# A change to a kernel

A Trainium2 kernel in raw Bass. Each change is traced through the code before it is run; then its result is given, and at the end why.

## The inputs

From the reference program:

~~~python
kernel_name = 'mk_macaron_d1_jaxref_r8_d968ab'
_drawn_inputs = setup_inputs
def setup_inputs(seed: int=0):
    np.random.seed(seed)
    _w = jnp.asarray
    def _L0_attn_setup():
        import jax, jax.numpy as jnp
        import numpy as np
        D_MODEL = 128
        N_HEADS = 4
        N_KV_HEADS = 2
        HEAD_DIM = D_MODEL // N_HEADS
        N_REP = N_HEADS // N_KV_HEADS
        EPS_RMS = 1e-06
        EPS_NORM = 1e-12
        def _rmsnorm(x, w):
            var = jnp.mean(jnp.square(x), axis=-1, keepdims=True)
            return x * jax.lax.rsqrt(var + EPS_RMS) * w
        def _l2norm(x):
            n = jnp.sqrt(jnp.sum(jnp.square(x), axis=-1, keepdims=True))
            return x / jnp.maximum(n, EPS_NORM)
        key = jax.random.key(seed)
        ks = jax.random.split(key, 8)
        B, L = (2, 512)
        s = 0.02
        return {'x': jax.random.normal(ks[0], (B, L, D_MODEL), dtype=jnp.float32), 'norm_w': jnp.ones((D_MODEL,), dtype=jnp.float32), 'Wq': jax.random.normal(ks[1], (D_MODEL, N_HEADS * HEAD_DIM), dtype=jnp.float32) * s, 'Wk': jax.random.normal(ks[2], (D_MODEL, N_KV_HEADS * HEAD_DIM), dtype=jnp.float32) * s, 'Wv': jax.random.normal(ks[3], (D_MODEL, N_KV_HEADS * HEAD_DIM), dtype=jnp.float32) * s, 'Wo': jax.random.normal(ks[4], (N_HEADS * HEAD_DIM, D_MODEL), dtype=jnp.float32) * s, 'gate': jnp.asarray(0.1, dtype=jnp.float32), 'log_temperature': jnp.asarray(np.log(10.0), dtype=jnp.float32)}
    _L0_attn_in = _L0_attn_setup()
    def _L0_ffn_setup():
        import jax, jax.numpy as jnp
        import numpy as np
        DIM = 128
        HIDDEN = 384
        SCALE = 1.0 / 127.0
        def _dequant(w_int, dtype):
            return w_int.astype(dtype) * jnp.asarray(SCALE, dtype)
        key = jax.random.key(seed)
        k_x, k_g, k_u, k_d = jax.random.split(key, 4)
        x = jax.random.normal(k_x, (4, 256, DIM), dtype=jnp.float32)
        w_gate = jax.random.randint(k_g, (HIDDEN, DIM), -127, 128, dtype=jnp.int32)
        w_up = jax.random.randint(k_u, (HIDDEN, DIM), -127, 128, dtype=jnp.int32)
        w_down = jax.random.randint(k_d, (DIM, HIDDEN), -127, 128, dtype=jnp.int32)
        return {'x': x, 'w_gate': w_gate, 'w_up': w_up, 'w_down': w_down}
    _L0_ffn_in = _L0_ffn_setup()
    _d = {'L0_attn_x': _L0_attn_in['x'], 'L0_attn_norm_w': _L0_attn_in['norm_w'], 'L0_attn_Wq': _L0_attn_in['Wq'], 'L0_attn_Wk': _L0_attn_in['Wk'], 'L0_attn_Wv': _L0_attn_in['Wv'], 'L0_attn_Wo': _L0_attn_in['Wo'], 'L0_attn_gate': _L0_attn_in['gate'], 'L0_attn_log_temperature': _L0_attn_in['log_temperature'], 'L0_ffn_w_gate': _L0_ffn_in['w_gate'], 'L0_ffn_w_up': _L0_ffn_in['w_up'], 'L0_ffn_w_down': _L0_ffn_in['w_down']}
    _x0 = _d['L0_attn_x']
    _d['L0_attn_x'] = jax.random.normal(jax.random.fold_in(jax.random.key(seed), 1), (8, 1024, 128), dtype=_x0.dtype)
    del _x0
    return _d
def setup_inputs(seed=0):
    import zlib
    import numpy as np
    out = dict(_drawn_inputs(seed))
    spreads = {'L0_attn_norm_w': (1.0, 0.6)}
    factors = {'L0_attn_Wq': 64.0, 'L0_attn_Wk': 64.0, 'L0_attn_Wv': 64.0, 'L0_attn_Wo': 64.0}
    for name, (base, spread) in spreads.items():
        noise = np.random.default_rng([zlib.crc32(name.encode()), seed]).standard_normal(out[name].shape)
        drawn = base * np.exp(spread * noise) if base else spread * noise
        out[name] = jnp.asarray(drawn.astype(out[name].dtype))
    for name, factor in factors.items():
        out[name] = (out[name] * factor).astype(out[name].dtype)
    return out
~~~

## The kernel

This version passes the check below. Parts that the changes do not touch are left out, as marked.

~~~python
import concourse.bass as bass
from concourse import mybir
from contextlib import ExitStack
dt = mybir.dt
ALU = mybir.AluOpType
ACT = mybir.ActivationFunctionType
AXX = mybir.AxisListType.X
def macaron_kernel(nc, x, norm_w, wq, wk, wv, wo, gate, log_temp, w_gate, w_up, w_down, out):
    f32, f16, bf16, i32 = dt.float32, dt.float16, dt.bfloat16, dt.int32
    P = 128
    B, L, D = x.shape
    HID = w_gate.shape[0]
    NJ = HID // P
    DQ, DK = wq.shape[1], wk.shape[1]
    HD = 32
    NH, NKV = DQ // HD, DK // HD
    NQK = NH + NKV
    TPC = 4
    CH = TPC * P
    NT = B * L // P
    NC = NT // TPC
    TPB = L // P
    QCS = L // CH
    LN_EPS, RMS_EPS, L2_MIN = 1e-5, 1e-6, 1e-12
    QSCALE = 64.0
    HOT = 32.0
# ... lines 27 to 30 left out
    with ctx:
        def sb(name, shape, d=f32):
            return ctx.enter_context(nc.sbuf_tensor(name, shape, d))
        def sem(name):
            return ctx.enter_context(nc.semaphore(name))
        X = sb("X", [P, NT, D])
        ident16 = sb("ident16", [P, P], f16)
        ident32 = sb("ident32", [P, P])
        causal = sb("causal", [P, P], bf16)
# ... lines 40 to 49 left out
        QKVO = sb("QKVO", [P, 2, DQ + 2 * DK + D], f16)
        NQKV = DQ + 2 * DK
# ... lines 52 to 59 left out
        hotflag = sb("hotflag", [1, 1], i32)
# ... lines 61 to 64 left out
        k_exp = sb("k_exp", [P, 1])
# ... lines 66 to 77 left out
        HL = [sb(f"HL{i}", [P, NJ, CH], f16) for i in range(2)]
        AMV = [sb(f"AMV{i}", [P, TPC, 2]) for i in range(2)]
        AN = [sb(f"AN{i}", [P, TPC, P]) for i in range(2)]
        AS = [sb(f"AS{i}", [P, 2, TPC, P], f16) for i in range(2)]
        rv = [sb(f"rv{i}", [P, TPC]) for i in range(2)]
        RMS = [sb(f"RMS{i}", [P, TPC]) for i in range(2)]
# ... lines 84 to 91 stand in the diff
        KT = [sb(f"KT{i}", [P, NKV, L], f16) for i in range(2)]
        V = [sb(f"V{i}", [P, TPB, NQKV]) for i in range(2)]
        PT = [sb(f"PT{i}", [P, NH, CH]) for i in range(2)]
        PVS = sb("PVS", [P, 2, CH])
        RD = sb("RD", [P, CH])
# ... lines 97 to 100 left out
        OH = sb("OH", [P, CH], f16)
        OL = sb("OL", [P, CH], f16)
        bank = [ctx.enter_context(nc.psum_tensor(f"bank{i}", [P, 2, CH], f32)) for i in range(4)]
        GU = bank[0:NJ]
        XP = bank[3][:, 0, :].bitcast(f16).rearrange("p (s n) -> p s n", s=2)
        DN = bank[3][:, 1, :].rearrange("p (t d) -> p t d", t=TPC)
# ... lines 107 to 112 stand in the diff
        (s_w, s_wo_in, s_one, s_wready, s_wprep, s_wt, s_wpe, s_kact, s_const) = [sem("s_" + n) for n in (
            "w", "wo_in", "one", "wready", "wprep", "wt", "wpe", "kact", "const")]
        (s_stat, s_rstd, s_xn, s_xh, s_xp, s_xt, s_gu, s_silu, s_h, s_hh, s_hl, s_dn,
         s_res, s_out) = [sem("s_" + n) for n in (
# ... lines 117 to 125 stand in the diff
                step(i, i)
            with eng.Fori(0, (n - head - tail) // 2) as it:
                for u in range(2):
# ... lines 129 to 131 left out
        def pipeline(eng, ops, early=(), after={}):
            lo, hi = min(o for o, _ in ops), max(o for o, _ in ops)
            first = 2 - lo
            first += (NC - hi - first) % 2
            def step(k, c):
                for off, op in ops:
                    if 0 <= k + off < NC and (op, k + off) not in early:
# ... lines 139 to 144 stand in the diff
            for i in range(NC - hi, NC - lo):
                step(i, i)
                if i in after:
                    after[i]()
# ... lines 149 to 155 left out
        def ffn_x_lo(e, k, c, ph, parity):
            if k % 2 != parity:
                return
            e.wait_ge(s_xh, c + NC * ph + 1)
            e.tensor_tensor(XS[k % 2][:, 1, :, :], XN[k % 2][:, :, :], XS[k % 2][:, 0, :, :],
                            ALU.subtract).then_inc(s_xl[k % 2], 2)
        def ffn_dve(e, ph, when, after={}):
            def stats(k, c):
                if ph == 0:
                    e.wait_ge(s_xin[k % 2], (c - k % 2) * 8 + 16)
                g = c + NC * ph
                if k >= 1 or ph:
                    e.wait_ge(s_stat, 2 * g)
                for t in range(TPC):
                    i = e.bn_stats(bns[:, t, :], tile(c, t))
                i.then_inc(s_stat, 1)
            def sums_there(k, c):
                e.wait_ge(s_stat, 2 * (c + NC * ph) + 1)
# ... lines 174 to 177 left out
            def normalise(k, c):
# ... lines 179 to 186 left out
            def hidden(k, c, j):
                n = (c + NC * ph) * NJ + j
                e.wait_ge(s_silu, n + 1)
                if k >= 1 or ph:
                    e.wait_ge(s_hh, n - NJ + 1)
                    e.wait_ge(s_hl, n - NJ + 1)
                e.scalar_tensor_tensor(H[j][:, :], SG[j][:, :], k_isilu[:, 0:1], GU[j][:, 1, :],
                                       ALU.mult, ALU.mult).then_inc(s_h, 1)
            def residual(k, c):
                e.wait_ge(s_dn, c + NC * ph + 1)
                e.scalar_tensor_tensor(tiles(c), DN, k_ffn[:, 0:1], tiles(c),
                                       ALU.mult, ALU.add).then_inc(s_res, 1)
            def x_lo(k, c):
                ffn_x_lo(e, k, c, ph, 1)
            stages = (stats, sums_there, aggregate)
            if ph:
                early = [[(op, c) for c in range(2) for op in stages] + [(normalise, 0)] +
                         [(op, 2) for op in stages] + [(normalise, 1)]]
            else:
                early = [[(op, 0) for op in stages] + [(normalise, 0)], [(op, 1) for op in stages]]
# ... lines 207 to 210 left out
            early = sum(early, [])
# ... lines 212 to 216 left out
        def ffn_pool(e, ph, when, after={}):
            def rstd(k, c):
                g = c + NC * ph
                e.wait_ge(s_stat, 2 * g + 2)
                if k >= 2 or ph:
                    e.wait_ge(s_xn, g - 1)
                e.tensor_tensor(RS[k % 2][:, :], MV[k % 2][:, :, 1], eps_ln[:, :], ALU.add)\
                    .then_inc(s_rstd, 1)
                e.wait_ge(s_rstd, 2 * g + 1)
                e.tensor_tensor(RS[k % 2][:, :], RS[k % 2][:, :], nhalf[:, 0:TPC], ALU.pow)\
                    .then_inc(s_rstd, 1)
            def h_lo(k, c, j):
                n = (c + NC * ph) * NJ + j
                e.wait_ge(s_hh, n + 1)
                e.tensor_tensor(HL[k % 2][:, j, :], H[j][:, :], HH[k % 2][:, j, :],
                                ALU.subtract).then_inc(s_hl, 1)
            def x_lo(k, c):
                ffn_x_lo(e, k, c, ph, 0)
            early = [(rstd, 0), (rstd, 1), (x_lo, 0)] if ph else [(rstd, 0), (x_lo, 0), (rstd, 1)]
            if when == 0:
                for op, c in early:
                    op(c, c)
                return
            pipeline(e, [(3, rstd), (2, x_lo)] +
                     [(0, lambda k, c, j=j: h_lo(k, c, j)) for j in range(NJ)], early, after)
        def ffn_act(e, ph, when, after={}):
            def x_hi(k, c):
                g = c + NC * ph
                e.wait_ge(s_xn, g + 1)
                if k >= 2 or ph:
                    e.wait_ge(s_xp, g - 1)
                e.activation(XS[k % 2][:, 0, :, :], XN[k % 2][:, :, :], ACT.Copy).then_inc(s_xh, 1)
            def xt_out(k, c):
                e.wait_ge(s_xp, c + NC * ph + 1)
                e.activation(XT[k % 2][:, :, :], XP, ACT.Copy).then_inc(s_xt, 1)
            def silu(k, c, j):
                n = (c + NC * ph) * NJ + j
                e.wait_ge(s_gu, n + 1)
                if k >= 1 or ph:
                    e.wait_ge(s_h, n - NJ + 1)
                e.activation(SG[j][:, :], GU[j][:, 0, :], ACT.Silu, scale=k_silu[:, 0:1])\
                    .then_inc(s_silu, 1)
            def h_hi(k, c, j):
                n = (c + NC * ph) * NJ + j
                e.wait_ge(s_h, n + 1)
                if j == 0 and (k >= 2 or ph):
# ... lines 263 to 269 stand in the diff
                return
            def op(f, j):
                return lambda k, c: f(k, c, j)
# ... lines 273 to 279 stand in the diff
                if k >= 1 or ph:
                    e.wait_ge(s_xt, g)
                for part in range(2):
                    for t in range(TPC):
                        i = e.transpose(XP[:, part, t * P:(t + 1) * P], XS[k % 2][:, part, t, :],
                                        ident16[:, :])
                i.then_inc(s_xp, 1)
            def gate_up(k, c, j):
                n = (c + NC * ph) * NJ + j
                if j == 0:
                    e.wait_ge(s_xt, c + NC * ph + 1)
                if k >= 1 or ph:
                    e.wait_ge(s_h, n - NJ + 1)
                for w in range(2):
                    passes = [(0, 0), (0, 1)] + [(1, 0)] * low
                    for a, (wp, xp) in enumerate(passes):
                        i = e.matmul(GU[j][:, w, :], WT[:, wp, w * NJ + j, :], XT[k % 2][:, xp, :],
                                     start=a == 0, stop=a == len(passes) - 1)
                i.then_inc(s_gu, 1)
            def down(k, c):
                g = c + NC * ph
                e.wait_ge(s_hl, (g + 1) * NJ)
                if k >= 1 or ph:
                    e.wait_ge(s_res, g)
                for t in range(TPC):
                    passes = [(hp, wp, j) for hp, wp in [(0, 0), (1, 0)] + [(0, 1)] * low
                              for j in range(NJ)]
                    for a, (hp, wp, j) in enumerate(passes):
                        i = e.matmul(DN[:, t, :],
                                     (HH, HL)[hp][k % 2][:, j, t * P:(t + 1) * P],
                                     WT[:, wp, 2 * NJ + j, :], start=a == 0,
                                     stop=a == len(passes) - 1)
                i.then_inc(s_dn, 1)
            early = [(x_t, 0)]
            if when == 0:
                x_t(0, 0)
# ... lines 316 to 322 stand in the diff
        USES = {0: [("x", 0), ("x", 1)], 1: [("qkv", 0, 0), ("qkv", 0, 1)],
                2: [("qkv", 1, 0), ("qkv", 1, 1)], 3: [("wo", 1)],
                7: [("t", 0, 0), ("t", 0, 1)], 8: [("t", 0, 2), ("wo", 0)],
                10: [("t", 1, 0), ("t", 1, 1)], 11: [("t", 1, 2)]}
        MOVED = {0: [], 1: [], 2: USES[0], 3: USES[1], 4: USES[2]}
# ... lines 328 to 333 stand in the diff
        def bank_uses(shift):
            def planned(us):
                return [v for u in us
                        for v in [u] + (row_uses(u[1]) if shift and u[0] == "t" and u[2] == 2 else [])]
# ... lines 338 to 351 left out
            PER = {a_cp: sum(u[0] == "qkv" for u in in_batch),
                   a_free: sum(u[0] != "qkv" for u in in_batch), a_full: len(in_batch)}
            def at_batch(s, k, b, v):
                return v if k is None or isinstance(b, int) else v + (b - k) * PER[s]
# ... lines 356 to 362 stand in the diff
            return uses_in, await_full, await_read, seq, USE
# ... lines 364 to 370 stand in the diff
                n = width(g)
                q0 = (qc + 1) * CH - n
                G = b * NG + g
                if k * NG + g >= 1:
                    e.wait_ge(a_exp, 2 * G + hp - 1)
                if hp == 0 and i == 0:
                    u = ("u", qc, 1) if shift else ("t", qc, 2)
                    await_read(e, *((k - 1, b - 1) if k else (None, None)), u)
                diag = i >= TPC * qc
                for h in range(2):
                    o = SCORES[hp][:, h, 0:n]
                    i_ = e.matmul(o, KT[k % 2][:, hp, i * P:(i + 1) * P],
                                  QT[k % 2][:, 2 * hp + h, q0:q0 + n], start=True, stop=True)
                if diag:
                    for h in range(2):
                        i_ = e.matmul(SCORES[hp][:, h, 0:P], ident16[:, :], causal[:, :], start=False,
                                      stop=True, skip_group_check=True)
                i_.then_inc(a_s, 1)
            def weigh(k, b, g):
# ... lines 390 to 392 left out
                e.wait_ge(a_exp, 2 * G + 2)
                again = i == 0 and k * QCS + qc >= 1
                if again:
                    e.wait_ge(a_pvc, 2 * (b * QCS + qc) - 1)
# ... lines 397 to 401 left out
                if again:
                    e.wait_ge(a_pvc, 2 * (b * QCS + qc))
                for h in range(NH):
                    i_ = e.matmul(PVD[HD * h:HD * h + HD, 1, CH - n:CH], ones32[:, :],
                                  PT[g % 2][:, h, 0:n], start=i == 0, stop=done,
                                  skip_group_check=True)
                i_.then_inc(a_pv, 1)
# ... lines 409 to 424 stand in the diff
                            i_ = e.transpose(m16[:, (part * TPC + t) * P:(part * TPC + t + 1) * P],
                                             AS[half][:, part, t, :], ident16[:, :])
# ... lines 427 to 436 stand in the diff
                    if u[0] == "t":
                        e.wait_ge(a_lo, rb * 2 + u[1] + 1)
                        e.wait_ge(a_h2, rb * 2 + u[1] + 1)
                    else:
                        e.wait_ge(a_mx, (rb * 2 + u[1] + 1) * 3)
                    for h in range(2):
                        for t in range(TPC):
                            i_ = e.transpose(
                                m16[:, (h * TPC + t) * P:(h * TPC + t + 1) * P],
                                ST[u[1]][:, t, 2 * u[2] + h, :, :].rearrange("p s d -> p (s d)"),
                                ident16[:, :])
                elif u[0] == "m":
                    half, h, t, kb = u[1:]
                    if (h, t, kb) == (0, 0, 0):
# ... lines 451 to 471 stand in the diff
            def step(k, b):
                for g in range(NG):
# ... lines 474 to 480 left out
                    if k == 0 and g == 0:
                        for u in late:
                            use(None, None, u)
# ... lines 484 to 491 stand in the diff
                n = width(g)
                G = b * NG + g
                for hp in range(2):
                    e.wait_ge(a_s, 2 * G + hp + 1)
                    if hp == 0 and k * NG + g >= 2:
                        e.wait_ge(a_pv, G - 1)
                    e.activation(PT[g % 2][:, 2 * hp:2 * hp + 2, 0:n], SCORES[hp][:, :, 0:n], ACT.Exp,
                                 scale=k_exp[:, 0:1]).then_inc(a_exp, 1)
            def x_hi(m, half, k, b):
                e.wait_ge(a_xn, m + 1)
                if m is not half:
                    await_full(e, k, b, ("x", half))
                e.activation(AS[half][:, 0, :, :], AN[half][:, :, :], ACT.Copy).then_inc(a_xh, 1)
            def qkv_out(kk, m, k, b, half):
                for c in range(2):
                    src = await_full(e, k, b, ("qkv", half, c))
                    t0 = half * TPC + 2 * c
                    e.activation(V[kk % 2][:, t0:t0 + 2, :], src.rearrange("p (t n) -> p t n", t=2),
                                 ACT.Copy).then_inc(a_cp, 1)
                await_read(e, k, b, ("qkv", half, 1))
                t0 = half * TPC
                if not (isinstance(m, int) and m < 1):
                    e.wait_ge(a_ss, 2 * m - 1)
                e.activation(SQ[:, :, :], V[kk % 2][:, t0:t0 + TPC, 0:DQ + DK], ACT.Square)\
                    .then_inc(a_sq, 1)
            def stack_hi(m, half):
                e.wait_ge(a_qn, m + 1)
                e.activation(ST[half][:, :, :, 0, :], QN[half][:, :, :, :], ACT.Copy).then_inc(a_hi, 1)
            def o_hi(m):
                e.wait_ge(a_on, m + 1)
                e.activation(OH[:, :], ON[:, :], ACT.Copy).then_inc(a_oh, 1)
            def pv_out(m, G, first=False):
                e.wait_ge(a_pv, G)
                if not first:
                    e.wait_ge(a_on, m)
# ... lines 527 to 536 stand in the diff
            def step(k, b):
                m0 = 2 * (b + 1)
                for g in range(NG):
                    if g == 0 and k >= 1:
                        pv_out(b * 2 - 1, b * NG)
                    if g == G0:
# ... lines 543 to 566 left out
        def att_pool(e, first=None):
            def rstds(m, half):
# ... lines 569 to 571 left out
                e.tensor_tensor(rv[half][:, :], AMV[half][:, :, 1], eps_ln[:, :], ALU.add).then_inc(a_coef, 1)
                e.wait_ge(a_coef, 5 * m + 1)
                e.tensor_tensor(RMS[half][:, :], rv[half][:, :], eps_rms[:, :], ALU.mult).then_inc(a_coef, 1)
# ... lines 575 to 579 left out
                e.tensor_tensor(A1[half][:, :], rv[half][:, :], one[:, :], ALU.add).then_inc(a_coef, 1)
                e.tensor_tensor(B1[half][:, :], rv[half][:, :], AMV[half][:, :, 0], ALU.mult).then_inc(a_coef, 1)
            def x_lo(m, half):
# ... lines 583 to 585 left out
            def norms(m, half):
                e.wait_ge(a_ss, 2 * m + 2)
                if not (isinstance(m, int) and m < 2):
                    e.wait_ge(a_qn, m - 1)
                e.tensor_tensor(R[half][:, :, :], SS[half][:, :, :],
                                nhalf[:, :].rearrange("p (t h) -> p t h", t=TPC), ALU.pow)\
                    .then_inc(a_r, 1)
            def stack_lo(m, half):
                e.wait_ge(a_hi, m + 1)
                e.tensor_tensor(ST[half][:, :, 0:NH, 2, :], QN[half][:, :, 0:NH, :],
                                ST[half][:, :, 0:NH, 0, :], ALU.subtract)
                e.tensor_tensor(ST[half][:, :, NH:NQK, 1, :], QN[half][:, :, NH:NQK, :],
                                ST[half][:, :, NH:NQK, 0, :], ALU.subtract).then_inc(a_lo, 1)
            def o_lo(m):
                e.wait_ge(a_oh, m + 1)
                e.tensor_tensor(OL[:, :], ON[:, :], OH[:, :], ALU.subtract).then_inc(a_ol, 1)
# ... lines 602 to 612 stand in the diff
            def step(k, b):
                m0 = 2 * (b + 1)
                nxt = k + 1 < B
# ... lines 616 to 633 left out
        def att_dve(e, shift, first=None):
            _, await_full, await_read, _, _ = bank_uses(shift)
            def stats(m, c, half):
                if not (isinstance(m, int) and m < 2):
                    e.wait_ge(a_coef, 5 * m - 5)
                if not (isinstance(m, int) and m < 1):
                    e.wait_ge(a_stat, 2 * m)
                for t in range(TPC):
                    i = e.bn_stats(bns[:, t, :], tile(c, t))
                i.then_inc(a_stat, 1)
                e.wait_ge(a_stat, 2 * m + 1)
                e.memset(bridge[:, :], 0.0)
                for t in range(TPC):
                    i = e.bn_aggr(AMV[half][:, t, :], bns[:, t, :])
                i.then_inc(a_stat, 1)
            def normalise(m, c, half):
# ... lines 650 to 656 left out
            def add_norm(m, c, half):
# ... lines 658 to 663 left out
            def xt_out(k, b, half):
                src = await_full(e, k, b, ("x", half))
                e.tensor_copy(XT[half][:, :, :], src.bitcast(f16).rearrange("p (s n) -> p s n", s=2))\
                    .then_inc(a_free, 1)
            def sums(m, half):
                e.wait_ge(a_sq, m + 1)
                if not (isinstance(m, int) and m < 2):
                    e.wait_ge(a_r, m - 1)
                e.tensor_reduce(SS[half][:, :, :], SQ[:, :, :].rearrange("p t (h d) -> p t h d", d=HD),
                                AXX, ALU.add).then_inc(a_ss, 1)
                e.wait_ge(a_ss, 2 * m + 1)
                e.tensor_scalar(SS[half][:, :, :], SS[half][:, :, :], 1.0 / (QSCALE * QSCALE), k_lim[:, 0:1],
                                ALU.mult, ALU.max).then_inc(a_ss, 1)
            def unit(kk, m, half):
                e.wait_ge(a_r, m + 1)
# ... lines 679 to 686 left out
            def stack_hi2(m, half):
# ... lines 688 to 691 left out
                e.tensor_copy(ST[half][:, :, NH:NQK, 2, :], ST[half][:, :, NH:NQK, 0, :]).then_inc(a_h2, 1)
            def t_out(kk, k, b, half, j, u="t"):
                src = await_full(e, k, b, (u, half, j)).bitcast(f16)
# ... lines 695 to 697 left out
                e.tensor_copy(dst, src).then_inc(a_free, 1)
            def transposed(kk, m, k, b, half):
# ... lines 700 to 703 left out
                for _, h, t, kb in [u[1:] for u in row_uses(half) if u[0] == "m"]:
                    src = await_full(e, k, b, ("m", half, h, t, kb))
                    e.tensor_reduce(MX[:, kb, t, h:h + 1], src[:, 0:CH if kb < half else (t + 1) * P],
                                    AXX, ALU.max).then_inc(a_free, 1)
                await_read(e, k, b, ("m", half, NH - 1, TPC - 1, half))
                e.tensor_tensor(MN[:, :, :], MX[:, 0, :, :], MX[:, half, :, :], ALU.max)\
                    .then_inc(a_mx, 1)
                e.wait_ge(a_mx, 3 * m + 1)
                e.tensor_scalar(ST[half][:, :, 0:NH, 3, 0], MN[:, :, :], -1.0, None, ALU.mult)\
                    .then_inc(a_mx, 1)
                e.wait_ge(a_mx, 3 * m + 2)
                e.scalar_tensor_tensor(ST[half][:, :, 0:NH, 3, 1], MN[:, :, :], -1.0,
                                       ST[half][:, :, 0:NH, 3, 0], ALU.mult, ALU.subtract)\
                    .then_inc(a_mx, 1)
                for j in range(2):
                    t_out(kk, k, b, half, j, "u")
            def o_norm(m, first=False):
                e.wait_ge(a_pvc, 2 * m + 2)
                if not first:
                    e.wait_ge(a_ol, m)
                e.reciprocal(RD[:, :], PVS[:, 1, :]).then_inc(a_rd, 1)
                e.wait_ge(a_rd, m + 1)
                e.tensor_tensor(ON[:, :], PVS[:, 0, :], RD[:, :], ALU.mult).then_inc(a_on, 1)
            def wo_out(k, b, u, c):
# ... lines 728 to 747 stand in the diff
                add_norm(2 + half, 2 + half, half)
            def step(k, b):
                m0 = (b + 1) * 2
                nxt = k + 1 < B
# ... lines 752 to 782 left out
                if k + 2 < B:
                    add_norm(m0 + 2, m0 + 2, 0)
                    add_norm(m0 + 3, m0 + 3, 1)
# ... lines 786 to 793 stand in the diff
                att(e, False)
        on_all = [[0, P], [1, 1]]
        @block.sync
        def _(e):
            e.dma_start(X[:, 0:TPC, :], xt[:, 0:TPC, :]).then_inc(s_xin[0], 16)
            e.dma_start(w_int[:, 0:NJ, :], w_gate.rearrange("(j p) d -> p j d", p=P)).then_inc(s_w, 16)
# ... lines 800 to 808 left out
            for c in range(NC):
                e.wait_ge(s_res, NC + c + 1)
                e.dma_start(ot[:, c * TPC:(c + 1) * TPC, :], X[:, c * TPC:(c + 1) * TPC, :])\
                    .then_inc(s_out, 16)
            e.wait_ge(s_out, NC * 16)
        @block.gpsimd
        def _(e):
# ... lines 816 to 826 left out
            e.memset(ST[0][:, :, NH:NQK, 3, 0:2], 1.0)
            e.memset(ST[1][:, :, NH:NQK, 3, 0:2], 1.0)
            for m in (ident16, ident32):
                e.affine_select(out=m[:, :], in_=m[:, :], compare_op=ALU.not_equal, fill=1.0, base=0,
                                pattern=[[-1, P]], channel_multiplier=1)
# ... lines 832 to 840 stand in the diff
        def _(e):
            e.dma_start(qkvo[:, 0:DQ], wq).then_inc(s_wo_in, 16)
            e.dma_start(qkvo[:, DQ:DQ + DK], wk).then_inc(s_wo_in, 16)
            e.dma_start(qkvo[:, DQ + DK:NQKV], wv).then_inc(s_wo_in, 16)
            e.dma_start(qkvo[:, NQKV:], wo).then_inc(s_wo_in, 16)
# ... lines 846 to 849 left out
            e.activation(k_exp[:, :], lt_t[:, :], ACT.Exp).then_inc(s_kact, 1)
            ffn_act(e, 0, 0)
            w16 = WT[:, :, :, :].rearrange("p s j n -> p (s j) n")
            for r in range(3):
                e.wait_ge(s_wpe, 3 + r)
                lo, hi = 8 * r, min(8 * r + 8, 6 * NJ)
# ... lines 856 to 864 stand in the diff
            n = [0]
            def link(i):
                n[0] += 1
                i.then_inc(s_one, 1)
                e.wait_ge(s_one, n[0])
# ... lines 870 to 886 left out
            e.tensor_scalar(m4[:, 3:4], m4[:, 2:3], 2.0, None, ALU.mult).then_inc(s_wprep, 1)
# ... lines 888 to 902 left out
            link(e.tensor_scalar(k_silu[:, :], pw[:, 0:1], 1.0 / 127.0, None, ALU.mult))
            link(e.reciprocal(k_isilu[:, :], k_silu[:, :]))
# ... lines 905 to 910 stand in the diff
            def attention_weights():
                link(e.tensor_scalar(qkvo[:, 0:NQKV], qkvo[:, 0:NQKV], ipw[:, 2:3], None, ALU.mult))
                link(e.tensor_scalar(qkvo[:, NQKV:], qkvo[:, NQKV:], ipw[:, 3:4], None, ALU.mult))
                link(e.tensor_copy(QKVO[:, 0, :], qkvo[:, :]))
                link(e.tensor_tensor(QKVO[:, 1, :], qkvo[:, :], QKVO[:, 0, :], ALU.subtract))
                link(e.tensor_scalar(k_lim[:, :], ipw[:, 2:3], ipw[:, 2:3], None, ALU.mult))
# ... lines 917 to 933 stand in the diff
            e.wait_ge(s_const, 2)
            e.wait_ge(s_wprep, 1)
            e.matmul(bank[0][0:4, 0, 0:P], colmax[:, :], ident32[:, :], is_transpose=True,
# ... lines 937 to 948 left out
            e.matmul(bank[1][0:1, 1, 0:P], lomax[:, :], ident32[:, :], is_transpose=True,
                     start=True, stop=True).then_inc(s_wpe, 1)
            ffn_pe(e, 0, 0, 0)
# ... lines 952 to 968 stand in the diff
    import numpy as _np
    import concourse.bacc as _bacc
    from concourse.bass_utils import run_bass_kernel_spmd as _run
# ... lines 972 to 985 left out
~~~

## The check

Each version is built for the chip and then run in the instruction-level simulator with its race detector on. The run must end, and the outputs must be finite and agree with the reference within bounds. A version can fail by a data race, a semaphore race, a deadlock, NaN or inf, wrong values, a read of memory that it has not written, or a refusal by the build. The simulator fills memory that was never written with NaN and refuses most reads of bytes that still belong to an earlier tile.

## Change 1, to the kernel above

~~~diff
--- before.py
+++ after.py
@@ -84,8 +84,11 @@
         A1 = [sb(f"A1{i}", [P, TPC]) for i in range(2)]
         B1 = [sb(f"B1{i}", [P, TPC]) for i in range(2)]
         SQ = sb("SQ", [P, TPC, NQK * HD])
-        SS = [sb(f"SS{i}", [P, TPC, NQK]) for i in range(2)]
-        R = [sb(f"R{i}", [P, TPC, NQK]) for i in range(2)]
+        SS2 = sb("SS", [P, 2, TPC, NQK])
+        R2 = sb("R", [P, 2, TPC, NQK])
+        RT = sb("RT", [P, 2, TPC, NQK])
+        SS = [SS2[:, i, :, :] for i in range(2)]
+        R = [R2[:, i, :, :] for i in range(2)]
         QN = [sb(f"QN{i}", [P, TPC, NQK, HD]) for i in range(2)]
         ST = [sb(f"ST{i}", [P, TPC, NQK, 4, HD], f16) for i in range(2)]
         QT = [sb(f"QT{i}", [P, NH, L], f16) for i in range(2)]
@@ -107,6 +110,7 @@
         SCORES = bank[0:2]
         PVD = bank[2][:, :, :]
         MB = [bank[3][:, i, :] for i in range(2)]
+        FB = [bank[0][:, i, :] for i in range(2)]
         w_bank = [bank[2][:, 0, :], bank[2][:, 1, :], bank[0][:, 1, :]]
         s_xl = [sem(f"s_xl{i}") for i in range(2)]
         s_xin = [sem(f"s_xin{i}") for i in range(2)]
@@ -117,9 +121,9 @@
             "stat", "rstd", "xn", "xh", "xp", "xt", "gu", "silu", "h", "hh", "hl", "dn",
             "res", "out")]
         (a_stat, a_rstd, a_coef, a_xn, a_y, a_xh, a_xl, a_sq, a_ss, a_r, a_qn, a_hi, a_h2, a_lo, a_full,
-         a_free, a_cp, a_s, a_exp, a_pv, a_pvc, a_rd, a_on, a_oh, a_ol, a_mx) = [sem("a_" + n) for n in (
+         a_free, a_cp, a_s, a_exp, a_pv, a_pvc, a_rd, a_on, a_oh, a_ol, a_mx, a_nr) = [sem("a_" + n) for n in (
             "stat", "rstd", "coef", "xn", "y", "xh", "xl", "sq", "ss", "r", "qn", "hi", "h2", "lo",
-            "full", "free", "cp", "s", "exp", "pv", "pvc", "rd", "on", "oh", "ol", "mx")]
+            "full", "free", "cp", "s", "exp", "pv", "pvc", "rd", "on", "oh", "ol", "mx", "nr")]
         block = ctx.enter_context(nc.Block())
         def drive(eng, step, n, head, tail):
             for i in range(head):
@@ -139,6 +143,8 @@
                         op(k + off, c + off)
             for i in range(-hi, first):
                 step(i, i)
+                if i in after:
+                    after[i]()
             with eng.Fori(0, (NC - hi - first) // 2) as it:
                 for u in range(2):
                     step(first + u, it * 2 + (first + u))
@@ -263,7 +269,7 @@
                     e.wait_ge(s_dn, c + NC * ph - 1)
                 e.activation(HH[k % 2][:, j, :], H[j][:, :], ACT.Copy)\
                     .then_inc(s_hh, 1)
-            early = [(x_hi, 0), (x_hi, 1)] if ph else [(x_hi, 0)]
+            early = [(x_hi, 0), (x_hi, 1), (xt_out, 0)] if ph else [(x_hi, 0)]
             if when == 0:
                 for op, c in early:
                     op(c, c)
@@ -273,7 +279,7 @@
             pipeline(e, [(2, x_hi), (0, op(silu, 1)), (0, op(h_hi, 0)), (0, op(silu, 2)),
                          (0, op(h_hi, 1)), (1, op(silu, 0)), (0, op(h_hi, 2)), (2, xt_out)],
                      early, after)
-        def ffn_pe(e, ph, low, when=1):
+        def ffn_pe(e, ph, low, when=1, after={}):
             def x_t(k, c):
                 g = c + NC * ph
                 e.wait_ge(s_xl[k % 2], g - k % 2 + 2)
@@ -316,7 +322,7 @@
                 return
             pipeline(e, [(1, x_t), (0, lambda k, c: gate_up(k, c, 1)),
                          (0, lambda k, c: gate_up(k, c, 2)), (1, lambda k, c: gate_up(k, c, 0)),
-                         (-1, down)], early)
+                         (-1, down)], early, after)
         groups = [(qc, i) for qc in range(QCS) for i in range(TPC * (qc + 1))]
         NG = len(groups)
         G0 = TPC
@@ -328,6 +334,9 @@
         FIRST = [("x", 0), ("x", 1)] + [("qkv", h, c) for h in range(2) for c in range(2)] + \
                 [("t", 0, j) for j in range(3)]
         LATE = [("t", 1, j) for j in range(3)]
+        EARLY = FIRST[0:6]
+        def slot(n):
+            return FB[n % 2] if n < len(FIRST) else MB[n % 2]
         def row_uses(half):
             return [("m", half, h, t, kb) for h in range(NH) for t in range(TPC)
                     for kb in range(half + 1)] + [("u", half, j) for j in range(2)]
@@ -356,7 +365,7 @@
             def await_full(e, k, b, u):
                 n = USE[k, u][0]
                 e.wait_ge(a_full, at_batch(a_full, k, b, n + 1))
-                return MB[n % 2]
+                return slot(n)
             def await_read(e, k, b, u):
                 n, s, v = USE[k, u]
                 e.wait_ge(s, at_batch(s, k, b, v))
@@ -364,7 +373,7 @@
         def width(g):
             qc, i = groups[g]
             return CH - max(0, i - TPC * qc) * P
-        def att_pe(e, shift):
+        def att_pe(e, shift, early=None):
             uses_in, _, await_read, seq, USE = bank_uses(shift)
             def scores(k, b, g, hp):
                 qc, i = groups[g]
@@ -409,16 +418,18 @@
             def use(k, b, u):
                 rb = 0 if k is None else b + 1 if u[0] != "wo" else b - u[1]
                 n = USE[k, u][0]
-                q = n % 2
+                MBq = slot(n)
                 if n >= 2:
                     pk, pu = seq[n - 2]
                     if k is None or isinstance(b, int):
                         await_read(e, pk, pk, pu)
                     else:
                         await_read(e, pk, b + (pk - k), pu)
-                m16 = MB[q].bitcast(f16)
+                m16 = MBq.bitcast(f16)
                 if u[0] == "x":
                     half = u[1]
+                    if k is None and half == 0:
+                        e.wait_ge(s_h, (NC - 1) * NJ + 1)
                     e.wait_ge(a_xl, rb * 2 + half + 1)
                     for part in range(2):
                         for t in range(TPC):
@@ -427,10 +438,12 @@
                 elif u[0] == "qkv":
                     half = u[1]
                     await_read(e, k, b, ("x", half))
+                    if k is None:
+                        e.wait_ge(s_wready, 2)
                     for t in range(2):
                         tt = 2 * u[2] + t
                         for a, (xp, wp) in enumerate([(0, 0), (1, 0), (0, 1)]):
-                            i_ = e.matmul(MB[q][:, t * NQKV:(t + 1) * NQKV],
+                            i_ = e.matmul(MBq[:, t * NQKV:(t + 1) * NQKV],
                                           XT[half][:, xp, tt * P:(tt + 1) * P],
                                           QKVO[:, wp, 0:NQKV], start=a == 0, stop=a == 2)
                 elif u[0] in "tu":
@@ -451,21 +464,28 @@
                         await_read(e, k, b, ("t", half, 2))
                     kp = 0 if k is None else (k + 1) % 2
                     n_ = CH if kb < half else (t + 1) * P
-                    i_ = e.matmul(MB[q][:, 0:n_], QT[kp][:, h, half * CH + t * P:half * CH + t * P + P],
+                    i_ = e.matmul(MBq[:, 0:n_], QT[kp][:, h, half * CH + t * P:half * CH + t * P + P],
                                   KT[kp][:, h // 2, kb * CH:kb * CH + n_], start=True, stop=True)
                     if kb == half:
-                        i_ = e.matmul(MB[q][:, t * P:(t + 1) * P], causal[:, :], ident16[:, :],
+                        i_ = e.matmul(MBq[:, t * P:(t + 1) * P], causal[:, :], ident16[:, :],
                                       start=False, stop=True, skip_group_check=True)
                 else:
                     e.wait_ge(a_ol, rb * 2 + u[1] + 1)
                     for t in range(TPC):
                         for a, (o_, wp) in enumerate([(OH, 0), (OL, 0), (OH, 1)]):
-                            i_ = e.matmul(MB[q][:, t * P:(t + 1) * P], o_[:, t * P:(t + 1) * P],
+                            i_ = e.matmul(MBq[:, t * P:(t + 1) * P], o_[:, t * P:(t + 1) * P],
                                           QKVO[:, wp, NQKV:], start=a == 0, stop=a == 2)
                 i_.then_inc(a_full, 1)
             first = [u for k, u in seq if k is None and u[:2] not in (("t", 1), ("m", 1), ("u", 1))]
             late = [u for k, u in seq if k is None and u not in first]
-            for u in first:
+            if early is not None:
+                for u in early:
+                    use(None, None, u)
+                return
+            for u in FIRST[len(EARLY):]:
+                use(None, None, u)
+            e.wait_ge(s_res, NC)
+            for u in first[len(FIRST):]:
                 use(None, None, u)
             scores(0, 0, 0, 0)
             scores(0, 0, 0, 1)
@@ -484,8 +504,16 @@
                     for u in uses_in(k, g):
                         use(k, b, u)
             drive(e, step, B, 1, 3)
-            use(B, B, ("wo", 1))
-            await_read(e, B, B, ("wo", 1))
+            for u in (("wo", 1), ("wo", 0)):
+                await_read(e, B - 1, B - 1, u)
+            ffn_pe(e, 1, 0, 0)
+        def last_wo(e):
+            e.wait_ge(a_ol, B * QCS)
+            for t in range(TPC):
+                for a, (o_, wp) in enumerate([(OH, 0), (OL, 0), (OH, 1)]):
+                    i = e.matmul(MB[1][:, t * P:(t + 1) * P], o_[:, t * P:(t + 1) * P],
+                                 QKVO[:, wp, NQKV:], start=a == 0, stop=a == 2)
+            i.then_inc(a_full, 1)
         def att_act(e, shift, first=None):
             _, await_full, await_read, _, _ = bank_uses(shift)
             def exps(k, b, g):
@@ -527,10 +555,11 @@
                 for i in range(2):
                     e.activation(PVS[:, i, :], PVD[:, i, :], ACT.Copy).then_inc(a_pvc, 1)
             if first is not None:
-                x_hi(first[1], first[1], None, None)
+                if first[0] == "x_hi":
+                    x_hi(first[1], first[1], None, None)
+                else:
+                    qkv_out(0, first[1], None, None, first[1])
                 return
-            for half in range(2):
-                qkv_out(0, half, None, None, half)
             stack_hi(0, 0)
             exps(0, 0, 0)
             stack_hi(1, 1)
@@ -602,11 +631,9 @@
             if first is not None:
                 {"rstds": rstds, "x_lo": x_lo}[first[0]](first[1], first[1])
                 return
-            norms(0, 0)
             stack_lo(0, 0)
-            norms(1, 1)
+            stack_lo(1, 1)
             rstds(2, 0)
-            stack_lo(1, 1)
             rstds(3, 1)
             x_lo(2, 0)
             x_lo(3, 1)
@@ -728,20 +755,40 @@
                 src = await_full(e, k, b, u).rearrange("p (t d) -> p t d", t=TPC)
                 e.scalar_tensor_tensor(tiles(c), src, k_wo[:, 0:1], tiles(c), ALU.mult, ALU.add)\
                     .then_inc(a_free, 1)
+            def first_norms():
+                e.wait_ge(a_ss, 4)
+                e.tensor_scalar(R2[:, :, :, :].bitcast(i32), SS2[:, :, :, :].bitcast(i32), -0.5,
+                                float(0x5f3759df), ALU.mult, ALU.add).then_inc(a_nr, 1)
+                for r in range(3):
+                    e.wait_ge(a_nr, 3 * r + 1)
+                    e.scalar_tensor_tensor(RT[:, :, :, :], R2[:, :, :, :], -0.5, SS2[:, :, :, :],
+                                           ALU.mult, ALU.mult).then_inc(a_nr, 1)
+                    e.wait_ge(a_nr, 3 * r + 2)
+                    e.tensor_tensor(RT[:, :, :, :], RT[:, :, :, :], R2[:, :, :, :], ALU.mult)\
+                        .then_inc(a_nr, 1)
+                    e.wait_ge(a_nr, 3 * r + 3)
+                    i = e.scalar_tensor_tensor(R2[:, :, :, :], RT[:, :, :, :], 1.5, R2[:, :, :, :],
+                                               ALU.add, ALU.mult)
+                    i.then_inc(a_nr if r < 2 else a_r, 1 if r < 2 else 2)
             if first is not None:
-                {"stats": stats, "normalise": normalise, "add_norm": add_norm}[first[0]](
-                    first[1], first[1], first[1])
+                if first[0] == "xt_out":
+                    xt_out(None, None, first[1])
+                elif first[0] == "sums":
+                    sums(first[1], first[1])
+                elif first[0] == "norms":
+                    first_norms()
+                else:
+                    {"stats": stats, "normalise": normalise, "add_norm": add_norm}[first[0]](
+                        first[1], first[1], first[1])
                 return
-            for half in range(2):
-                xt_out(None, None, half)
-            sums(0, 0)
-            sums(1, 1)
-            stats(2, 2, 0)
-            stats(3, 3, 1)
             for half in range(2):
                 unit(0, half, half)
                 stack_hi2(half, half)
+            for half in range(2):
                 transposed(0, half, None, None, half)
+                if half == 0:
+                    stats(2, 2, 0)
+                    stats(3, 3, 1)
             for half in range(2):
                 normalise(2 + half, 2 + half, half)
             for half in range(2):
@@ -786,8 +833,7 @@
             drive(e, step, B, 1, 3)
             o_norm(B * 2 - 1)
             wo_out(B, B, ("wo", 1), B * 2 - 1)
-        def by_heat(e, att):
-            hot = e.value_load(hotflag[0:1, 0:1], min_val=0, max_val=1)
+        def by_heat(e, hot, att):
             with e.If(hot > 0):
                 att(e, True)
             with e.Else():
@@ -832,9 +878,8 @@
             e.affine_select(out=causal[:, :], in_=causal[:, :], compare_op=ALU.is_ge, fill=MASKED,
                             base=0, pattern=[[1, P]], channel_multiplier=-1).then_inc(s_const, 1)
             ffn_pool(e, 0, 0)
-            ffn_pool(e, 0, 1, {NC - 3: lambda: att_pool(e, ("rstds", 0)),
-                               NC - 2: lambda: att_pool(e, ("rstds", 1)),
-                               NC - 1: lambda: [att_pool(e, ("x_lo", h)) for h in range(2)]})
+            ffn_pool(e, 0, 1, {NC - 3: lambda: [att_pool(e, ("rstds", h)) for h in range(2)],
+                               NC - 2: lambda: [att_pool(e, ("x_lo", h)) for h in range(2)]})
             att_pool(e)
             ffn_pool(e, 1, 1)
         @block.scalar
@@ -856,9 +901,11 @@
                 src = w_bank[r].bitcast(f16).rearrange("p (j n) -> p j n", n=P)
                 e.activation(w16[:, lo:hi, :], src[:, 0:hi - lo, :], ACT.Copy).then_inc(s_wt, 1)
             e.wait_ge(s_wready, 1)
-            ffn_act(e, 0, 1, {NC - 1: lambda: [att_act(e, False, ("x_hi", h)) for h in range(2)]})
+            hot = e.value_load(hotflag[0:1, 0:1], min_val=0, max_val=1)
+            ffn_act(e, 0, 1, {NC - 2: lambda: [att_act(e, False, ("x_hi", h)) for h in range(2)],
+                              NC - 1: lambda: [att_act(e, False, ("qkv", h)) for h in range(2)]})
             e.wait_ge(s_wready, 2)
-            by_heat(e, att_act)
+            by_heat(e, hot, att_act)
             ffn_act(e, 1, 1)
         @block.vector
         def _(e):
@@ -905,6 +952,8 @@
             link(e.tensor_scalar(k_ffn[:, :], k_silu[:, :], k_silu[:, 0:1], 0.5 / 127.0, ALU.mult,
                                  ALU.mult))
             link(e.tensor_scalar(k_ffn[:, :], k_ffn[:, :], pw[:, 1:2], None, ALU.mult))
+            e.wait_ge(s_kact, 1)
+            link(e.tensor_scalar(hotflag[:, :], k_exp[0:1, 0:1], HOT, None, ALU.is_gt))
             e.wait_ge(s_wpe, 6)
             link(e.tensor_reduce(lo1[:, :], bank[1][0:1, 1, 0:P], AXX, ALU.max))
             e.tensor_scalar(loflag[:, :], lo1[:, :], 0.0, None, ALU.is_gt).then_inc(s_wready, 1)
@@ -917,17 +966,18 @@
                 link(e.tensor_scalar(k_lim[:, :], k_lim[:, :], (L2_MIN / QSCALE) ** 2, 1e-37, ALU.mult,
                                      ALU.max))
                 link(e.tensor_scalar(k_wo[:, :], gate_t[:, :], pw[:, 2:3], pw[:, 3:4], ALU.mult, ALU.mult))
-                e.wait_ge(s_kact, 1)
-                link(e.tensor_scalar(hotflag[:, :], k_exp[0:1, 0:1], HOT, None, ALU.is_gt))
                 e.tensor_scalar(k_exp[:, :], k_exp[:, :], 1.0 / (QSCALE * QSCALE), None, ALU.mult)\
                     .then_inc(s_wready, 1)
             def first_rows(stage):
                 for half in range(2):
                     att_dve(e, False, (stage, half))
-            ffn_dve(e, 0, 1, {NC - 4: lambda: first_rows("stats"),
-                              NC - 1: lambda: (first_rows("normalise"), attention_weights()),
-                              NC: lambda: first_rows("add_norm")})
-            by_heat(e, att_dve)
+            hot = e.value_load(hotflag[0:1, 0:1], min_val=0, max_val=1)
+            ffn_dve(e, 0, 1, {NC - 4: lambda: (first_rows("stats"), attention_weights()),
+                              NC - 3: lambda: first_rows("normalise"),
+                              NC - 2: lambda: first_rows("add_norm"),
+                              NC - 1: lambda: first_rows("xt_out"),
+                              NC: lambda: (first_rows("sums"), att_dve(e, False, ("norms",)))})
+            by_heat(e, hot, att_dve)
             ffn_dve(e, 1, 1)
         @block.tensor
         def _(e):
@@ -952,17 +1002,15 @@
             e.wait_ge(s_wt, 3)
             e.wait_ge(s_wready, 1)
             low = e.value_load(loflag[0:1, 0:1], min_val=0, max_val=1)
-            def ffn(ph):
+            hot = e.value_load(hotflag[0:1, 0:1], min_val=0, max_val=1)
+            def ffn(ph, after):
                 with e.If(low > 0):
-                    ffn_pe(e, ph, 1)
+                    ffn_pe(e, ph, 1, 1, after)
                 with e.Else():
-                    ffn_pe(e, ph, 0)
-            ffn(0)
-            e.wait_ge(s_res, NC)
-            e.wait_ge(s_wready, 2)
-            by_heat(e, att_pe)
-            ffn_pe(e, 1, 0, 0)
-            ffn(1)
+                    ffn_pe(e, ph, 0, 1, after)
+            ffn(0, {NC - 1: lambda: att_pe(e, False, EARLY)})
+            by_heat(e, hot, att_pe)
+            ffn(1, {-1: lambda: last_wo(e)})
 _INS = ["L0_attn_x", "L0_attn_norm_w", "L0_attn_Wq", "L0_attn_Wk", "L0_attn_Wv", "L0_attn_Wo",
         "L0_attn_gate", "L0_attn_log_temperature", "L0_ffn_w_gate", "L0_ffn_w_up", "L0_ffn_w_down"]
 def kernel(**inputs):
~~~

### Trace

**Step 1. The diff.**
- `SS2`, `R2` and `RT` are [P,2,TPC,NQK]; `SS[i]` and `R[i]` become views.
- `FB` = the two halves of `bank[0]`. A new semaphore `a_nr` appears.
- `pipeline`: `after` is also tried in the head loop.
- `ffn_act`: `(xt_out, 0)` joins the phase-1 early list. `ffn_pe` takes `after`.
- `EARLY = FIRST[0:6]`, and `slot(n)` picks FB for n < 9, MB otherwise. `await_full` and `use` go through it, with added waits on `s_h` and `s_wready`.
- `att_pe`: an early part, `wait_ge(s_res, NC)` moved, a new tail, `last_wo`.
- `att_act`: `qkv_out` becomes a `first` stage.
- `att_pool`: `norms(0)` and `norms(1)` removed; `stack_lo(1,1)` before `rstds(2,0)`.
- `att_dve`: `first_norms`; `xt_out` and `sums` become stages; `unit`/`stack_hi2` of both halves now precede `transposed`; `stats(2)`/`stats(3)` follow `transposed(0)`.
- `by_heat` takes `hot`, loaded earlier; `hotflag` is written earlier.
- The `after` keys on all engines move.

**Step 2. Do the keys fire?** NT = 64 and NC = 16. PE has hi = 1, lo = -1, first = 3: head -1..2, loop 3..14, tail 15, 16. Key 15 lies in the tail and key -1 in the head. Pool has hi = 3, lo = 0, tail 13..15, so 13 and 14 fire. ACT has hi = 2, lo = 0, tail 14, 15, so both keys fire. The DVE keys 12..16 span the range from NC-4 to NC that the earlier version already used at both ends.

**Step 3. hotflag.** It is written by a `link` after `wait_ge(s_kact, 1)`, and `k_exp` is not yet rescaled. `s_wready` rises to 1 afterwards, and ACT and PE both wait for 1 before `value_load`. DVE loads it after the link's `s_one` wait. ACT raises `s_kact` before its `s_wpe` waits, so nothing blocks there.

**Step 4. First norms.** Counting `a_nr`: the seed gives 1; round 0 waits 1, 2, 3 and leaves 4; round 1 waits 4, 5, 6 and leaves 7; round 2 waits 7, 8, 9 and raises `a_r` by 2. Arithmetic: RT = -0.5·R·SS·R, then R = (RT+1.5)·R, a Newton step for the inverse root. The seed is an fp32 computation on integer operands. The Trainium skill (VectorE: DVE Perf Modes) gives exactness only below 2^24, so the seed near 1.6e9 is rounded by tens of units, harmless to a guess refined three times. SS is floored by `k_lim` at 1e-37 or more, so the bits are positive. Both SS halves are ready through `wait_ge(a_ss, 4)`. Pool's later `norms(2)` waits `a_qn` 1, which follows `unit(0)` and so `a_r` = 2; the two incrementers are ordered.

**Step 5. FB against GU[0].** Use n = 0 writes `bank[0][:,0]` after `s_h` >= 15·3+1 = 46, which is `hidden(15,0)`; that op waited on `silu(15,0)`. Both readers of bank 0 are therefore done. Use n = 1 follows on PE and writes the other 2 KiB bank. XT is overwritten by DVE only after `a_full` of the x use, and PE matmuls complete in program order, so `gate_up(15,2)` has read XT by then.

**Step 6. Could the early part block?** PE step 15 runs `gate_up(15,1)`, `gate_up(15,2)`, `down(14)`, then x0, x1, qkv00, 01, 10, 11. DVE runs `residual(14)`, then `xt_out` twice. qkv10 waits `a_cp` 1 and qkv11 waits `a_cp` 2, both raised by ACT `qkv_out(0)`. ACT's `SQ` for m = 1 waits `a_ss` 1, raised by DVE `sums(0)` after `residual(15)`. That needs `down(15)` at PE step 16, and PE needs only `a_cp` 2 to get there. This drains. `s_wready` 2 comes from DVE after step 12.

**Step 7. Scores against FB.** t00, t01, t02 are n = 6, 7, 8 in FB[0], FB[1], FB[0]. `scores(0,0,0,0)` writes `bank[0]` after `await_read` of `("t",0,2)`, or of `("u",0,1)` with shift. DVE reads these uses in order, so the t01 read is covered as well. The MB uses start at n = 9, after `s_res` 16.

**Step 8. The reordered DVE start.** DVE's branch now begins:
`for half in range(2): unit(0, half, half); stack_hi2(half, half)`, and only then `transposed(0, half, ...)`.
`stack_hi2(1,1)` executes `e.tensor_copy(ST[half][:, :, NH:NQK, 2, :], ST[half][:, :, NH:NQK, 0, :])`. Slot 0 of ST[1] is written by ACT in `stack_hi`: `e.activation(ST[half][:, :, :, 0, :], QN[half]...).then_inc(a_hi, 1)`. The copy must wait for `a_hi` >= 2. The head of `stack_hi2` (688 to 691) is left out, but the data dependence is printed, and the earlier version could not be race-free without such a wait.

**Step 9. When does `a_hi` reach 2?** ACT's order is unchanged context: `stack_hi(0, 0)`, `exps(0, 0, 0)`, `stack_hi(1, 1)`. ACT is a strict FIFO (TensorE: Matmul & The Clock Gate, in the Trainium skill). `exps(0,0,0)` has G = 0 and waits `a_s` >= 1 for hp = 0. Only `scores` raises `a_s`.

**Step 10. When does `a_s` reach 1?** On PE, `scores(0,0,0,0)` comes after t00, t01, t02 and has `await_read(... ("t", 0, 2))`. t02 is n = 8 and first waits for the read of n = 6. These reads are the `a_free` increments of `t_out`. Is `t_out` reached before `stack_hi2(1)`? Its `half` = 0 calls belong to `transposed(0, 0, ...)`, whose first lines are left out but whose shift part shows the same helper. The KT and QT that `scores` reads have no other printed producer. Under the new order `transposed(0, 0)` stands behind `stack_hi2(1, 1)`.

**Step 11. The cycle.** DVE `stack_hi2(1)` waits `a_hi` 2; ACT sits in `exps(0,0,0)` at `a_s` 1 before it can issue `stack_hi(1)`; PE sits at t02 or at `scores`, waiting for DVE's `a_free`; DVE cannot reach `t_out`. Values at the stop: `a_hi` = 1, `a_s` = 0, `a_free` = 2 (the two x reads). Before the change, `transposed(0)` ran between `stack_hi2(0)` and `unit(1)`, so `a_s` rose and ACT moved on. With shift the score waits on `("u",0,1)`, also inside `transposed(0)`, so both branches stop.

**Step 12. Remaining places.** Pool's `stack_lo(1,1)` also waits `a_hi` 2 and joins the stall without causing it, since `a_lo` = 1 is already given. `last_wo` waits `a_ol` 16 and follows the x_t/XP work on the other half of bank 3. The phase-1 early `xt_out(0)` needs `x_t(0)` from `att_pe`'s tail, which does not wait on it. No earlier fault appears.

**Step 13. Weighing.** The three-engine cycle holds on every schedule and is met at the start of the attention branch. Its one unseen link is the wait inside `stack_hi2`; without it the copy would race with ACT. The forecast is a hang.

Verdict before the run: it deadlocks (chance of passing: 4 in 100).

### Result

The version deadlocked.

~~~text
DeadlockException: Deadlock detected!
simulate(): machine quiescent with 17 timeline(s) still parked — deadlock:
  core 0 I-11352: parked on SemWait { wait: SyncWait { sync_type: semaphore, id: 142, ant_name: Some("a_free"), wait_mode: sem_ge_imm, wait_value: Some(3), wait_reg: None }, receive_overhead_ns: 12 }
  core 0 I-1862: parked on SemWait { wait: SyncWait { sync_type: semaphore, id: 144, ant_name: Some("a_s"), wait_mode: sem_ge_imm, wait_value: Some(1), wait_reg: None }, receive_overhead_ns: 8 }
  core 0 I-313: parked on SemWait { wait: SyncWait { sync_type: semaphore, id: 138, ant_name: Some("a_hi"), wait_mode: sem_ge_imm, wait_value: Some(2), wait_reg: None }, receive_overhead_ns: 35 }
  core 0 I-5374: parked on SemWait { wait: SyncWait { sync_type: semaphore, id: 138, ant_name: Some("a_hi"), wait_mode: sem_ge_imm, wait_value: Some(2), wait_reg: None }, receive_overhead_ns: 7 }
[cut]
~~~

## Trying a fix

Step 11 found this cycle: `a_hi` 2, `a_s` 1 and `a_free` 3 are the message's waits on DVE, ACT and PE, with another `a_hi` 2 likely Pool's. ACT must issue `stack_hi(1, 1)` before `exps(0, 0, 0)`; `unit(1)` feeds it, so DVE's new order stays.

~~~diff
--- before.py
+++ after.py
@@ -562,6 +562,6 @@
                 return
             stack_hi(0, 0)
+            stack_hi(1, 1)
             exps(0, 0, 0)
-            stack_hi(1, 1)
             def step(k, b):
                 m0 = 2 * (b + 1)
~~~

`stack_hi(1, 1)` needs `a_qn` 2, which DVE's second `unit` gives before `stack_hi2(1, 1)`, so `a_hi` reaches 2 without a score. `transposed(0)` then frees PE and Pool passes `stack_lo(1, 1)`. No count changes, and both heat branches share the lines. The remaining risk is a fault hidden behind the stall, most likely in the new tail with `last_wo` and the early `xt_out`, whose ACT placement is unprinted. Chance of passing: 77 in 100.

The patched version passed the check.

The pass confirms the cycle and that no second fault hid behind it on the path that the simulator ran; the patched version was not run on a chip. The drawn `log_temperature` is log 10, so `k_exp` is about 10, below `HOT`, and the run takes the branch without shift. What the text says of the shift branch rests on the code alone. The swap cures the fault and keeps every line of the change. It gives up having ACT's first `exps` queued ahead of `stack_hi(1, 1)`. By the printed waits, moving DVE's `stack_hi2` of half 1 behind `transposed(0)` should also do, at the price of part of the new order; it was not run. The message names no engine. Pool's `a_hi` wait is printed in `stack_lo`; DVE's is inferred, since the head of `stack_hi2` is left out.

## Why change 1 failed

The rule is the code's own waits: an engine's instruction queued behind an unmet wait cannot raise the semaphore that the wait's supplier needs. That ACT's queue is strict FIFO is what the Trainium skill states in TensorE: Matmul & The Clock Gate, so a chip would hang too (not run). Before the change, `transposed(0)` preceded the second `stack_hi2`, which protected the same ACT order.

The trace in hindsight. Steps 8 to 11 decided it, and the values that step 11 gave for the stop fit the parked waits. It left open whether PE sits at t02 or at `scores`; the target 3 settles it as t02, which awaits the read of n = 6. Step 8 inferred the left-out wait in `stack_hi2`, and step 10 the left-out head of `transposed`; the result supports both. Step 13 is therefore wrong to call the wait in `stack_hi2` the one unseen link: the head of `transposed`, on which step 10 rests, is unseen too. Step 12's view that Pool joins the stall without causing it fits the second `a_hi` wait. The trace named no second fault, and the pass of the patched version supports steps 4 to 7 in the simulator only.

To carry over. When one engine's prologue is reordered so that both halves' consumers precede the first half's later stage, follow each consumer's semaphore to its producer and check that no wait queued ahead of that producer depends, directly or through another engine, on the stage just postponed.
